# Rework of the one-hot double buffering, the PSUM placement of the second layer, and the order of work across the engines in the DLRM tower kernel

A Trainium2 kernel in raw Bass, reviewed for correctness before it was run.

## The reference

~~~python
import numpy as np
import jax
import jax.numpy as jnp
def _softmax(x, axis=-1):
    return jax.nn.softmax(x, axis=axis)
def _gelu(x):
    return jax.nn.gelu(x, approximate=True)
def _silu(x):
    return jax.nn.silu(x)
def _sigmoid(x):
    return jax.nn.sigmoid(x)
def _layernorm(x, axis=-1, eps=1e-05):
    m = jnp.mean(x, axis=axis, keepdims=True)
    v = jnp.var(x, axis=axis, keepdims=True)
    return (x - m) / jnp.sqrt(v + eps)
def _scatter_add(tgt, idx, src, axis=0):
    return tgt.at[idx].add(src)
def _segment_sum(src, seg, n):
    return jax.ops.segment_sum(src, seg, n)
kernel_name = 'mk_dlrm_tower_d1_rec_r8_39d510'
def setup_inputs(seed: int=0):
    np.random.seed(seed)
    _w = jnp.asarray
    def _rec_inputs():
        import jax
        import jax.numpy as jnp
        _tk = jax.random.key(seed)
        ids = jnp.stack([jax.random.randint(jax.random.fold_in(_tk, 200 + f), (512,), 0, v, jnp.int32) for f, v in enumerate([1250, 1000, 1000, 125000, 1250, 12500, 1250, 12500, 1250, 1250, 1250, 1250, 1000, 1000, 1000, 12500, 1250, 1250, 1000, 1000, 1250, 12500, 12500, 12500, 1000, 1000])], axis=1)
        tbl_0 = 0.05 * jax.random.normal(jax.random.fold_in(_tk, 500 + 0), (1250, 128), jnp.float32)
        tbl_1 = 0.05 * jax.random.normal(jax.random.fold_in(_tk, 500 + 1), (1000, 128), jnp.float32)
        tbl_2 = 0.05 * jax.random.normal(jax.random.fold_in(_tk, 500 + 2), (1000, 128), jnp.float32)
        tbl_3 = 0.05 * jax.random.normal(jax.random.fold_in(_tk, 500 + 3), (125000, 128), jnp.float32)
        tbl_4 = 0.05 * jax.random.normal(jax.random.fold_in(_tk, 500 + 4), (1250, 128), jnp.float32)
        tbl_5 = 0.05 * jax.random.normal(jax.random.fold_in(_tk, 500 + 5), (12500, 128), jnp.float32)
        tbl_6 = 0.05 * jax.random.normal(jax.random.fold_in(_tk, 500 + 6), (1250, 128), jnp.float32)
        tbl_7 = 0.05 * jax.random.normal(jax.random.fold_in(_tk, 500 + 7), (12500, 128), jnp.float32)
        tbl_8 = 0.05 * jax.random.normal(jax.random.fold_in(_tk, 500 + 8), (1250, 128), jnp.float32)
        tbl_9 = 0.05 * jax.random.normal(jax.random.fold_in(_tk, 500 + 9), (1250, 128), jnp.float32)
        tbl_10 = 0.05 * jax.random.normal(jax.random.fold_in(_tk, 500 + 10), (1250, 128), jnp.float32)
        tbl_11 = 0.05 * jax.random.normal(jax.random.fold_in(_tk, 500 + 11), (1250, 128), jnp.float32)
        tbl_12 = 0.05 * jax.random.normal(jax.random.fold_in(_tk, 500 + 12), (1000, 128), jnp.float32)
        tbl_13 = 0.05 * jax.random.normal(jax.random.fold_in(_tk, 500 + 13), (1000, 128), jnp.float32)
        tbl_14 = 0.05 * jax.random.normal(jax.random.fold_in(_tk, 500 + 14), (1000, 128), jnp.float32)
        tbl_15 = 0.05 * jax.random.normal(jax.random.fold_in(_tk, 500 + 15), (12500, 128), jnp.float32)
        tbl_16 = 0.05 * jax.random.normal(jax.random.fold_in(_tk, 500 + 16), (1250, 128), jnp.float32)
        tbl_17 = 0.05 * jax.random.normal(jax.random.fold_in(_tk, 500 + 17), (1250, 128), jnp.float32)
        tbl_18 = 0.05 * jax.random.normal(jax.random.fold_in(_tk, 500 + 18), (1000, 128), jnp.float32)
        tbl_19 = 0.05 * jax.random.normal(jax.random.fold_in(_tk, 500 + 19), (1000, 128), jnp.float32)
        tbl_20 = 0.05 * jax.random.normal(jax.random.fold_in(_tk, 500 + 20), (1250, 128), jnp.float32)
        tbl_21 = 0.05 * jax.random.normal(jax.random.fold_in(_tk, 500 + 21), (12500, 128), jnp.float32)
        tbl_22 = 0.05 * jax.random.normal(jax.random.fold_in(_tk, 500 + 22), (12500, 128), jnp.float32)
        tbl_23 = 0.05 * jax.random.normal(jax.random.fold_in(_tk, 500 + 23), (12500, 128), jnp.float32)
        tbl_24 = 0.05 * jax.random.normal(jax.random.fold_in(_tk, 500 + 24), (1000, 128), jnp.float32)
        tbl_25 = 0.05 * jax.random.normal(jax.random.fold_in(_tk, 500 + 25), (1000, 128), jnp.float32)
        _rk = jax.random.fold_in(_tk, 7)
        r_dense_features = -0.000520686 + 1.00062 * jax.random.normal(jax.random.fold_in(_rk, 101), (512, 128), jnp.float32)
        W_top1 = 0.0405887 * jax.random.normal(jax.random.fold_in(_tk, 801), (607, 512), jnp.float32)
        W_top2 = 0.0441942 * jax.random.normal(jax.random.fold_in(_tk, 802), (512, 256), jnp.float32)
        W_top3 = 0.0625 * jax.random.normal(jax.random.fold_in(_tk, 803), (256, 1), jnp.float32)
        b_top1 = jnp.zeros((512,), jnp.float32)
        b_top2 = jnp.zeros((256,), jnp.float32)
        return (r_dense_features, ids, tbl_0, tbl_1, tbl_2, tbl_3, tbl_4, tbl_5, tbl_6, tbl_7, tbl_8, tbl_9, tbl_10, tbl_11, tbl_12, tbl_13, tbl_14, tbl_15, tbl_16, tbl_17, tbl_18, tbl_19, tbl_20, tbl_21, tbl_22, tbl_23, tbl_24, tbl_25, W_top1, b_top1, W_top2, b_top2, W_top3)
    r_dense_features, ids, tbl_0, tbl_1, tbl_2, tbl_3, tbl_4, tbl_5, tbl_6, tbl_7, tbl_8, tbl_9, tbl_10, tbl_11, tbl_12, tbl_13, tbl_14, tbl_15, tbl_16, tbl_17, tbl_18, tbl_19, tbl_20, tbl_21, tbl_22, tbl_23, tbl_24, tbl_25, W_top1, b_top1, W_top2, b_top2, W_top3 = _rec_inputs()
    def _L0_rec_setup():
        import jax, jax.numpy as jnp
        import numpy as np
        NUM_SPARSE = 26
        EMBED_DIM = 128
        BATCH = 2048
        key = jax.random.key(seed)
        k1, k2 = jax.random.split(key)
        dense_features = jax.random.normal(k1, (BATCH, EMBED_DIM), dtype=jnp.float32)
        sparse_features = jax.random.normal(k2, (BATCH, NUM_SPARSE, EMBED_DIM), dtype=jnp.float32)
        return {'dense_features': dense_features, 'sparse_features': sparse_features}
    _L0_rec_all = _L0_rec_setup()
    _L0_rec_in = {k: v for k, v in _L0_rec_all.items() if k in ()}
    del _L0_rec_all
    return {'r_dense_features': r_dense_features, 'ids': ids, 'tbl_0': tbl_0, 'tbl_1': tbl_1, 'tbl_2': tbl_2, 'tbl_3': tbl_3, 'tbl_4': tbl_4, 'tbl_5': tbl_5, 'tbl_6': tbl_6, 'tbl_7': tbl_7, 'tbl_8': tbl_8, 'tbl_9': tbl_9, 'tbl_10': tbl_10, 'tbl_11': tbl_11, 'tbl_12': tbl_12, 'tbl_13': tbl_13, 'tbl_14': tbl_14, 'tbl_15': tbl_15, 'tbl_16': tbl_16, 'tbl_17': tbl_17, 'tbl_18': tbl_18, 'tbl_19': tbl_19, 'tbl_20': tbl_20, 'tbl_21': tbl_21, 'tbl_22': tbl_22, 'tbl_23': tbl_23, 'tbl_24': tbl_24, 'tbl_25': tbl_25, 'W_top1': W_top1, 'b_top1': b_top1, 'W_top2': W_top2, 'b_top2': b_top2, 'W_top3': W_top3}
def reference(r_dense_features, ids, tbl_0, tbl_1, tbl_2, tbl_3, tbl_4, tbl_5, tbl_6, tbl_7, tbl_8, tbl_9, tbl_10, tbl_11, tbl_12, tbl_13, tbl_14, tbl_15, tbl_16, tbl_17, tbl_18, tbl_19, tbl_20, tbl_21, tbl_22, tbl_23, tbl_24, tbl_25, W_top1, b_top1, W_top2, b_top2, W_top3):
    import jax
    import jax.numpy as jnp
    def _L0_rec_ref(dense_features, sparse_features):
        import jax, jax.numpy as jnp
        import numpy as np
        NUM_SPARSE = 26
        EMBED_DIM = 128
        BATCH = 2048
        F = NUM_SPARSE + 1
        combined = jnp.concatenate([dense_features[:, None, :], sparse_features], axis=1)
        interactions = jnp.einsum('bfd,bgd->bfg', combined, combined)
        iu, ju = jnp.triu_indices(F, k=1)
        interactions_flat = interactions[:, iu, ju]
        return jnp.concatenate([dense_features, interactions_flat], axis=1)
    e = jnp.stack([tbl_0[ids[:, 0]], tbl_1[ids[:, 1]], tbl_2[ids[:, 2]], tbl_3[ids[:, 3]], tbl_4[ids[:, 4]], tbl_5[ids[:, 5]], tbl_6[ids[:, 6]], tbl_7[ids[:, 7]], tbl_8[ids[:, 8]], tbl_9[ids[:, 9]], tbl_10[ids[:, 10]], tbl_11[ids[:, 11]], tbl_12[ids[:, 12]], tbl_13[ids[:, 13]], tbl_14[ids[:, 14]], tbl_15[ids[:, 15]], tbl_16[ids[:, 16]], tbl_17[ids[:, 17]], tbl_18[ids[:, 18]], tbl_19[ids[:, 19]], tbl_20[ids[:, 20]], tbl_21[ids[:, 21]], tbl_22[ids[:, 22]], tbl_23[ids[:, 23]], tbl_24[ids[:, 24]], tbl_25[ids[:, 25]]], axis=1)
    z = _L0_rec_ref(r_dense_features, e)
    z = z.reshape(z.shape[0], -1)
    h = jnp.concatenate([z, r_dense_features], axis=1)
    h = jnp.maximum(h @ W_top1 + b_top1, 0.0)
    h = jnp.maximum(h @ W_top2 + b_top2, 0.0)
    y = h @ W_top3
    return y
_drawn_inputs = setup_inputs
def setup_inputs(seed=0):
    import zlib
    import numpy as np
    out = dict(_drawn_inputs(seed))
    spreads = {'b_top1': (0.0, 0.1), 'b_top2': (0.0, 0.1)}
    factors = {}
    for name, (base, spread) in spreads.items():
        noise = np.random.default_rng([zlib.crc32(name.encode()), seed]).standard_normal(out[name].shape)
        drawn = base * np.exp(spread * noise) if base else spread * noise
        out[name] = jnp.asarray(drawn.astype(out[name].dtype))
    for name, factor in factors.items():
        out[name] = (out[name] * factor).astype(out[name].dtype)
    return out
~~~

## The kernel before

This version passed the check below.

~~~python
from contextlib import ExitStack
import concourse.bass as bass
from concourse import mybir
F32 = mybir.dt.float32
F32R = mybir.dt.float32r
I32 = mybir.dt.int32
U32 = mybir.dt.uint32
ALU = mybir.AluOpType
ACT = mybir.ActivationFunctionType
def bass_dlrm_tower(nc, ids, dense, tables, small_ids, small_tables, w1_pairs, w1_dense, w2, params, out):
    P = 128
    B, D = dense.shape
    NT = len(tables)
    NL = len(small_tables)
    NP = NL // 2
    F = NT + NL + 1
    TILES = B // P
    LAST = TILES - 1
    SLOT = 32
    NS = P // SLOT
    NQ = P // NS
    HALF = (F - 1) // 2
    KP = w1_pairs.shape[0]
    NKP = w1_pairs.shape[1]
    H1 = w1_pairs.shape[2]
    H2 = w2.shape[2]
    J1, J2 = H1 // P, H2 // P
    GF = 4
    groups = [list(range(a, min(a + GF, NT))) for a in range(0, NT, GF)]
    NG = len(groups)
    QC = 8
    NCH = NQ // QC
    QB = NQ // 2
    KR = 125
    LK = [small_tables[2 * p].shape[0] // KR for p in range(NP)]
    LKMAX = max(LK)
    kinds = sorted(set(LK))
    OH = 3
    ROWS = 3
    WARM, WARM_ON = 4, 6
    NJ = 1 + NL
    ACT_AT = [6, 3] + [1] * (NP - 2)
    assert all(small_tables[i].shape[0] == LK[i // 2] * KR for i in range(NL))
    def onehots_before(p):
        return sum(k - 1 for k in LK[:p])
    def parts_through(p):
        return 4 + 2 * p
    with ExitStack() as ctx:
        def sb(name, shape, dt=F32):
            return ctx.enter_context(nc.sbuf_tensor(name, shape, dt))
        def psum(name, shape):
            return ctx.enter_context(nc.psum_tensor(name, shape, F32))
        def sem(name):
            return ctx.enter_context(nc.semaphore(name))
        ids_sb = sb("ids_sb", [P, TILES, NT], I32)
        x_sb = sb("x_sb", [P, TILES, D])
        rows = sb("rows", [P, ROWS, NT, D])
        small_ids_sb = sb("small_ids_sb", [NL, B], I32)
        small_ids_r = sb("small_ids_r", [NL, B], F32R)
        select = sb("select", [NL, NL], F32R)
        ids_all = sb("ids_all", [P, 2, 2, B])
        featL = sb("featL", [P, TILES, NJ, P])
        table_sb = sb("table_sb", [P, 2, 2, LKMAX, D])
        table_hi = sb("table_hi", [P, 2, 2, LKMAX, D], F32R)
        table_lo = sb("table_lo", [P, 2, 2, LKMAX, D], F32R)
        onehot = sb("onehot", [P, OH, 2, B], F32R)
        onehot_act = sb("onehot_act", [P, 2, B], F32R)
        distance = sb("distance", [P, 2, B])
        row_no_i = sb("row_no_i", [P, len(kinds), LKMAX], I32)
        row_no = sb("row_no", [P, len(kinds), LKMAX])
        neg_row_no = sb("neg_row_no", [P, len(kinds), LKMAX])
        one = sb("one", [P, 1])
        ident = sb("ident", [P, P])
        featT = sb("featT", [P, 2, NQ, NS, SLOT])
        gramT = sb("gramT", [P, F + HALF, SLOT])
        pairs = sb("pairs", [P, 2, F, HALF])
        pairsT = sb("pairsT", [P, 2, NKP, P])
        w1p_sb = sb("w1p_sb", [P, NKP, H1])
        w1d_sb = sb("w1d_sb", [P, 2, H1])
        w2_sb = sb("w2_sb", [P, J1, H2])
        par_sb = sb("par_sb", [P, J1 + J2 + J2])
        h1T = sb("h1T", [P, 2, J1, P])
        h2T = sb("h2T", [P, 2, J2, P])
        y_sb = sb("y_sb", [1, P, TILES])
        w1x = w1d_sb[:, 0, :]
        tr_ps = psum("tr_ps", [P, 2, GF, P])
        gram_ps = psum("gram_ps", [P, 2, 2, 512])
        mlp_ps = psum("mlp_ps", [P, 2, 512])
        ids_in, small_ids_in, x_in = sem("ids_in"), sem("small_ids_in"), sem("x_in")
        w1p_in, w1d_in, w2_in, par_in = sem("w1p_in"), sem("w1d_in"), sem("w2_in"), sem("par_in")
        rows_in = [[sem(f"rows_in_{t}_{g}") for g in range(NG)] for t in range(TILES)]
        first_in = [sem(f"first_in_{n}") for n in range(4)]
        table_in = [None, None] + [sem(f"table_in_{i}") for i in range(2, NL)]
        ident_zero, ident_ready, pad_zero = sem("ident_zero"), sem("ident_ready"), sem("pad_zero")
        iota_done, row_no_ready, one_ready = sem("iota_done"), sem("row_no_ready"), sem("one_ready")
        select_ready, small_ids_cast = sem("select_ready"), sem("small_ids_cast")
        ids_spread, ids_ready, ids_ready_dve = sem("ids_spread"), sem("ids_ready"), sem("ids_ready_dve")
        hi_ready, lo_ready = sem("hi_ready"), sem("lo_ready")
        onehot_made, onehot_used = sem("onehot_made"), sem("onehot_used")
        distance_made, act_onehot_made = sem("distance_made"), sem("act_onehot_made")
        act_onehot_used = sem("act_onehot_used")
        lookup_stored, joined = sem("lookup_stored"), sem("joined")
        x_turned, x_stored, w1x_ready = sem("x_turned"), sem("x_stored"), sem("w1x_ready")
        tr_done, tr_stored = sem("tr_done"), sem("tr_stored")
        gram_done, gramT_ready = sem("gram_done"), sem("gramT_ready")
        pairs_ready, pairsT_done, pairsT_ready = sem("pairs_ready"), sem("pairsT_done"), sem("pairsT_ready")
        h1_done, h1_ready = sem("h1_done"), sem("h1_ready")
        h2_done, h2_ready = sem("h2_done"), sem("h2_ready")
        y_done, y_ready, y_out = sem("y_done"), sem("y_ready"), sem("y_out")
        def h1_block(t, j):
            if t == LAST:
                return (tr_ps[:, 0, 0, :], tr_ps[:, 1, 0, :], gram_ps[:, 0, 0, 0:P], gram_ps[:, 0, 1, 0:P])[j]
            return mlp_ps[:, j % 2, (j // 2) * P:(j // 2 + 1) * P]
        def pairs_block(t, c):
            if t == LAST:
                return (mlp_ps[0:KP, 1, 0:P], gram_ps[0:KP, 1, 0, 0:P], gram_ps[0:KP, 1, 1, 0:P])[c]
            return gram_ps[0:KP, t % 2, 0, c * P:(c + 1) * P]
        def y_block(t):
            return gram_ps[0:1, t % 2, 1, 0:P]
        def turn(t, g):
            return t * NG + g
        block = ctx.enter_context(nc.Block())
        PARTS = (slice(0, KR // 16 * 16), slice(KR // 16 * 16, KR))
        @block.sync
        def _(sp):
            def first_half(h, m):
                k = LK[0] // 2
                src = small_tables[m].rearrange("(p k) d -> p k d", p=KR)
                for part in PARTS:
                    sp.dma_start(table_sb[part, 0, m, h * k:(h + 1) * k, :],
                                 src[part, h * k:(h + 1) * k, :]).then_inc(first_in[2 * h + m], 16)
            def table(i):
                p = i // 2
                if p >= 2:
                    sp.wait_ge(lo_ready, parts_through(p - 2))
                src = small_tables[i].rearrange("(p k) d -> p k d", p=KR)
                for part in PARTS:
                    sp.dma_start(table_sb[part, p % 2, i % 2, 0:LK[p], :], src[part]).then_inc(table_in[i], 16)
            sp.dma_start(ids_sb[:, :, :], ids.rearrange("(p t) f -> p t f", t=TILES)).then_inc(ids_in, 16)
            sp.dma_start(small_ids_sb[:, :], small_ids).then_inc(small_ids_in, 16)
            for h in range(2):
                for m in range(2):
                    first_half(h, m)
            table(2)
            table(3)
            sp.dma_start(x_sb[:, :, :], dense.rearrange("(p t) d -> p t d", t=TILES)).then_inc(x_in, 16)
            for i in range(4, NL):
                table(i)
            sp.dma_start(par_sb[:, :], params).then_inc(par_in, 16)
            sp.dma_start(w1d_sb[:, :, :], w1_dense).then_inc(w1d_in, 16)
            sp.dma_start(w1p_sb[0:KP, :, :], w1_pairs).then_inc(w1p_in, 16)
            sp.dma_start(w2_sb[:, :, :], w2).then_inc(w2_in, 16)
            sp.wait_ge(y_ready, TILES)
            sp.dma_start(out.rearrange("(a p t) o -> a p (t o)", a=1, t=TILES), y_sb[:, :, :]).then_inc(y_out, 16)
            sp.wait_ge(y_out, 16)
        @block.gpsimd
        def _(pool):
            nc.gpsimd.memset(ident[:, :], 0.0).then_inc(ident_zero, 1)
            pool.wait_ge(ident_zero, 1)
            nc.gpsimd.affine_select(out=ident[:, :], in_=ident[:, :], compare_op=ALU.not_equal, fill=1.0,
                                    base=0, pattern=[[-1, P]], channel_multiplier=1).then_inc(ident_ready, 1)
            for m, n in enumerate(kinds):
                last = nc.gpsimd.iota(row_no_i[:, m, :], pattern=[[1, LKMAX]], base=0, channel_multiplier=n)
            last.then_inc(iota_done, 1)
            pool.wait_ge(ids_in, 16)
            for t in range(TILES):
                for g, fs in enumerate(groups):
                    if t >= ROWS:
                        pool.wait_ge(tr_done, turn(t - ROWS, g) + 1)
                    for f in fs:
                        pool.indirect_dma_start(
                            out=rows[:, t % ROWS, f, :], out_offset=None, in_=tables[f][:, :],
                            in_offset=bass.IndirectOffsetOnAxis(ap=ids_sb[:, t, f:f + 1].bitcast(U32), axis=0),
                        ).then_inc(rows_in[t][g], 16)
        @block.scalar
        def _(act):
            def first_high(h, m):
                k = LK[0] // 2
                act.wait_ge(first_in[2 * h + m], 32)
                nc.scalar.copy(table_hi[0:KR, 0, m, h * k:(h + 1) * k, :],
                               table_sb[0:KR, 0, m, h * k:(h + 1) * k, :]).then_inc(hi_ready, 1)
            def high_part(p, m):
                act.wait_ge(table_in[2 * p + m], 32)
                if p >= 2:
                    act.wait_ge(onehot_used, onehots_before(p - 1))
                nc.scalar.copy(table_hi[0:KR, p % 2, m, 0:LK[p], :],
                               table_sb[0:KR, p % 2, m, 0:LK[p], :]).then_inc(hi_ready, 1)
            def spread_ids(p):
                act.wait_ge(ids_spread, p + 1)
                if p >= 2:
                    act.wait_ge(onehot_used, onehots_before(p - 1))
                nc.scalar.copy(ids_all[0:KR, p % 2, :, :], mlp_ps[0:KR, :, :]).then_inc(ids_ready, 1)
            def last_onehot(p):
                k, kind = LK[p] - 1, kinds.index(LK[p])
                act.wait_ge(ids_ready, p + 1)
                if p >= 1:
                    act.wait_ge(act_onehot_used, p)
                nc.scalar.activation(distance[0:KR, :, :], ids_all[0:KR, p % 2, :, :], ACT.Abs,
                                     bias=neg_row_no[0:KR, kind, k:k + 1]).then_inc(distance_made, 1)
                act.wait_ge(distance_made, p + 1)
                nc.scalar.activation(onehot_act[0:KR, :, :], distance[0:KR, :, :], ACT.Relu, scale=-1.0,
                                     bias=one[0:KR, :]).then_inc(act_onehot_made, 1)
            def store_lookups(p):
                act.wait_ge(onehot_used, onehots_before(p + 1))
                for m in range(2):
                    nc.scalar.copy(featL[:, :, 1 + 2 * p + m, :],
                                   gram_ps[:, p % 2, m, :].rearrange("d (t p) -> d t p", t=TILES)).then_inc(lookup_stored, 1)
            def features(t, g):
                n = turn(t, g)
                fs = groups[g]
                act.wait_ge(tr_done, n + 1)
                if t >= 2 and g == 0:
                    act.wait_ge(gram_done, NCH * (t - 1))
                dst = featT[:, t % 2, :, :, NJ + fs[0]:NJ + fs[-1] + 1].rearrange("d q s f -> d f s q")
                src = tr_ps[:, n % 2, 0:len(fs), :].rearrange("d f (s q) -> d f s q", s=NS)
                nc.scalar.copy(dst, src).then_inc(tr_stored, 1)
            def hidden1(t, js):
                if t >= 2 and js[0] == 0:
                    act.wait_ge(h2_done, J2 * (t - 1))
                for j in js:
                    act.wait_ge(h1_done, t * J1 + j + 1)
                    nc.scalar.activation(h1T[:, t % 2, j, :], h1_block(t, j), ACT.Relu,
                                         bias=par_sb[:, j:j + 1]).then_inc(h1_ready, 1)
            def hidden2(t):
                if t >= 2:
                    act.wait_ge(y_done, t - 1)
                for j in range(J2):
                    act.wait_ge(h2_done, t * J2 + j + 1)
                    nc.scalar.activation(h2T[:, t % 2, j, :], mlp_ps[:, j, 0:P], ACT.Relu,
                                         bias=par_sb[:, J1 + j:J1 + j + 1]).then_inc(h2_ready, 1)
            def result(t):
                act.wait_ge(y_done, t + 1)
                nc.scalar.copy(y_sb[0:1, :, t], y_block(t)).then_inc(y_ready, 1)
            act.wait_ge(ids_spread, 1)
            nc.scalar.copy(ids_all[0:KR, 0, 0, :], mlp_ps[0:KR, 0, :]).then_inc(ids_ready, 1)
            for h in range(2):
                for m in range(2):
                    first_high(h, m)
            act.wait_ge(ids_ready_dve, 1)
            act.wait_ge(row_no_ready, 2)
            act.wait_ge(one_ready, 1)
            last_onehot(0)
            for p in range(NP):
                if p + 1 < NP:
                    high_part(p + 1, 0)
                    high_part(p + 1, 1)
                    spread_ids(p + 1)
                    last_onehot(p + 1)
                if p == 1:
                    act.wait_ge(x_turned, 1)
                    nc.scalar.copy(featL[:, :, 0, :], tr_ps[:, 0, :, :]).then_inc(x_stored, 1)
                if p >= 1:
                    store_lookups(p - 1)
                if p == NP - 1:
                    for g in range(NG):
                        features(0, g)
            store_lookups(NP - 1)
            act.wait_ge(par_in, 16)
            for g in range(NG):
                features(1, g)
            hidden1(0, (0, 1, 2, 3))
            hidden2(0)
            features(2, 0)
            result(0)
            hidden1(1, (0, 1))
            features(2, 1)
            hidden1(1, (2, 3))
            features(2, 2)
            hidden2(1)
            features(2, 3)
            result(1)
            features(3, 0)
            hidden1(2, (0, 1))
            features(3, 1)
            hidden1(2, (2, 3))
            hidden2(2)
            features(3, 2)
            result(2)
            features(3, 3)
            hidden1(3, (0, 1, 2, 3))
            hidden2(3)
            result(3)
        @block.vector
        def _(dve):
            def first_low(h, m):
                k = LK[0] // 2
                part = (slice(0, KR), 0, m, slice(h * k, (h + 1) * k))
                dve.wait_ge(hi_ready, 2 * h + m + 1)
                nc.vector.tensor_tensor(table_lo[part], table_sb[part], table_hi[part].bitcast(F32),
                                        ALU.subtract).then_inc(lo_ready, 1)
            def low_part(p, m):
                part = (slice(0, KR), p % 2, m, slice(0, LK[p]))
                dve.wait_ge(hi_ready, parts_through(p - 1) + m + 1)
                if p >= 2:
                    dve.wait_ge(onehot_used, onehots_before(p - 1))
                nc.vector.tensor_tensor(table_lo[part], table_sb[part], table_hi[part].bitcast(F32),
                                        ALU.subtract).then_inc(lo_ready, 1)
            def onehots(p, k):
                n = onehots_before(p) + k
                if n >= OH:
                    dve.wait_ge(onehot_used, n - OH + 1)
                nc.vector.tensor_scalar(onehot[0:KR, n % OH, :, :], ids_all[0:KR, p % 2, :, :],
                                        row_no[0:KR, kinds.index(LK[p]), k:k + 1], None,
                                        ALU.is_equal).then_inc(onehot_made, 1)
            def arrange_pairs(t):
                dve.wait_ge(gram_done, NCH * (t + 1))
                src = gram_ps[:, t % 2, :, 0:QB * F].rearrange("p b (q g) -> p g b q", g=F)
                nc.vector.transpose(gramT[:, 0:F, :].rearrange("p g (b q) -> p g b q", b=2), src).then_inc(gramT_ready, 1)
                dve.wait_ge(gramT_ready, 2 * t + 1)
                if t >= 2:
                    dve.wait_ge(pairsT_done, NKP * (t - 1))
                flat = gramT[:, :, :].rearrange("p g f -> p (g f)")
                FC = F // NKP
                for c in range(NKP):
                    if c > 0:
                        dve.wait_ge(gramT_ready, 2 * t + 2)
                    diag = bass.AP(flat.tensor, flat.offset + SLOT + c * FC * (SLOT + 1),
                                   [list(flat.ap[0]), [SLOT + 1, FC], [SLOT, HALF]])
                    nc.vector.tensor_copy(pairs[:, t % 2, c * FC:(c + 1) * FC, :], diag).then_inc(pairs_ready, 1)
                    if c == 0:
                        nc.vector.transpose(gramT[:, F:F + HALF, :].rearrange("p g (b q) -> p g b q", b=2),
                                            src[:, 0:HALF]).then_inc(gramT_ready, 1)
            def pairs_turned(t):
                if t >= 2:
                    dve.wait_ge(h1_done, J1 * (t - 1))
                for c in range(NKP):
                    dve.wait_ge(pairsT_done, NKP * t + (c + 1 if t == LAST else NKP))
                    nc.vector.tensor_copy(pairsT[0:KP, t % 2, c, :], pairs_block(t, c)).then_inc(pairsT_ready, 1)
            def join(t, fs, tables_stored):
                dve.wait_ge(x_stored, 1)
                dve.wait_ge(lookup_stored, tables_stored)
                if t >= 2:
                    dve.wait_ge(gram_done, NCH * (t - 1))
                dst = featT[:, t % 2, :, :, fs].rearrange("d q s f -> d f s q")
                nc.vector.tensor_copy(dst, featL[:, t, fs, :].rearrange("d f (s q) -> d f s q", s=NS)).then_inc(joined, 1)
            nc.vector.memset(one[:, :], 1.0).then_inc(one_ready, 1)
            nc.vector.memset(featT[:, :, :, :, F:SLOT], 0.0).then_inc(pad_zero, 1)
            dve.wait_ge(ident_ready, 1)
            nc.vector.tensor_copy(select[:, :], ident[0:NL, 0:NL]).then_inc(select_ready, 1)
            dve.wait_ge(iota_done, 1)
            nc.vector.tensor_copy(row_no[:, :, :], row_no_i[:, :, :]).then_inc(row_no_ready, 1)
            nc.vector.tensor_scalar(neg_row_no[:, :, :], row_no_i[:, :, :], -1.0, None,
                                    ALU.mult).then_inc(row_no_ready, 1)
            dve.wait_ge(small_ids_in, 16)
            nc.vector.tensor_copy(small_ids_r[:, :], small_ids_sb[:, :]).then_inc(small_ids_cast, 1)
            dve.wait_ge(ids_spread, 1)
            nc.vector.tensor_copy(ids_all[0:KR, 0, 1, :], mlp_ps[0:KR, 1, :]).then_inc(ids_ready_dve, 1)
            dve.wait_ge(ids_ready_dve, 1)
            dve.wait_ge(ids_ready, 1)
            dve.wait_ge(row_no_ready, 2)
            onehots(0, 0)
            first_low(0, 0)
            first_low(0, 1)
            onehots(0, 1)
            onehots(0, 2)
            first_low(1, 0)
            first_low(1, 1)
            for p in range(NP):
                if p >= 1:
                    dve.wait_ge(ids_ready, p + 1)
                for k in range(3 if p == 0 else 0, LK[p] - 1):
                    if p + 1 < NP and k in (3, 5):
                        low_part(p + 1, (k - 3) // 2)
                    onehots(p, k)
            join(0, slice(0, NJ - 2), NL - 2)
            join(0, slice(NJ - 2, NJ), NL)
            join(1, slice(0, NJ), NL)
            dve.wait_ge(w1d_in, 16)
            nc.vector.tensor_tensor(w1x, w1d_sb[:, 0, :], w1d_sb[:, 1, :], ALU.add).then_inc(w1x_ready, 1)
            arrange_pairs(0)
            pairs_turned(0)
            join(2, slice(0, NJ), NL)
            arrange_pairs(1)
            pairs_turned(1)
            join(3, slice(0, NJ), NL)
            arrange_pairs(2)
            pairs_turned(2)
            arrange_pairs(3)
            pairs_turned(3)
        @block.tensor
        def _(pe):
            def spread(p):
                if p >= 1:
                    pe.wait_ge(ids_ready, p)
                if p == 1:
                    pe.wait_ge(ids_ready_dve, 1)
                for m in range(2):
                    one_table = select[:, 2 * p + m:2 * p + m + 1]
                    every_row = bass.AP(one_table.tensor, one_table.offset, [list(one_table.ap[0]), [0, KR]])
                    last = nc.tensor.matmul(mlp_ps[0:KR, m, :], every_row, small_ids_r[:, :], start=True, stop=True)
                last.then_inc(ids_spread, 1)
            def product(p, m, part, k, rows_of_k, start=False, stop=False):
                return nc.tensor.matmul(gram_ps[:, p % 2, m, :], part[0:KR, p % 2, m, k, :], rows_of_k[0:KR, m, :],
                                        start=start, stop=stop)
            def lookups(p, k, first, stop):
                if k < LK[p] - 1:
                    n = onehots_before(p) + k
                    pe.wait_ge(onehot_made, n + 1)
                    rows_of_k = onehot[:, n % OH, :, :]
                else:
                    pe.wait_ge(act_onehot_made, p + 1)
                    rows_of_k = onehot_act[:, :, :]
                if p == 0:
                    h = k // (LK[0] // 2)
                    for m in range(2):
                        pe.wait_ge(hi_ready, 2 * h + m + 1)
                        product(p, m, table_hi, k, rows_of_k, start=first)
                    for m in range(2):
                        pe.wait_ge(lo_ready, 2 * h + m + 1)
                        last = product(p, m, table_lo, k, rows_of_k, stop=stop)
                else:
                    for m in range(2):
                        if first:
                            pe.wait_ge(hi_ready, parts_through(p - 1) + m + 1)
                            pe.wait_ge(lo_ready, parts_through(p - 1) + m + 1)
                        product(p, m, table_hi, k, rows_of_k, start=first)
                        last = product(p, m, table_lo, k, rows_of_k, stop=stop)
                if k == LK[p] - 1:
                    last.then_inc(act_onehot_used, 1)
                else:
                    last.then_inc(onehot_used, 1)
            def turn_features(t, g):
                n = turn(t, g)
                pe.wait_ge(rows_in[t][g], 16 * len(groups[g]))
                if n >= 2:
                    pe.wait_ge(tr_stored, n - 1)
                for i, f in enumerate(groups[g]):
                    last = nc.tensor.transpose(tr_ps[:, n % 2, i, :], rows[:, t % ROWS, f, :], ident[:, :])
                last.then_inc(tr_done, 1)
            def gram(t, cs=range(NCH)):
                if cs[0] == 0:
                    pe.wait_ge(joined, t + 2)
                    pe.wait_ge(tr_stored, turn(t, NG - 1) + 1)
                    if t >= 2:
                        pe.wait_ge(pairsT_ready, NKP * (t - 1))
                        pe.wait_ge(y_ready, t - 1)
                for c in cs:
                    for q in range(c * QC, (c + 1) * QC):
                        for s in range(NS):
                            own = featT[:, t % 2, q, s, :]
                            last = nc.tensor.matmul(gram_ps[SLOT * s:SLOT * (s + 1), t % 2, q // QB,
                                                            (q % QB) * F:(q % QB + 1) * F],
                                                    own, own[:, 0:F], start=True, stop=True)
                    last.then_inc(gram_done, 1)
            def turn_pairs(t):
                pe.wait_ge(gramT_ready, 2 * (t + 1))
                flat = pairs[:, t % 2, :, :].rearrange("p f k -> p (f k)")
                for c in range(NKP):
                    pe.wait_ge(pairs_ready, NKP * t + c + 1)
                    nc.tensor.transpose(pairs_block(t, c), flat[:, c * KP:(c + 1) * KP],
                                        ident[:, :]).then_inc(pairsT_done, 1)
            def layer1_dense(t, j):
                nc.tensor.matmul(h1_block(t, j), w1x[:, j * P:(j + 1) * P], featL[:, t, 0, :], start=True, stop=False)
            def layer1_pairs(t, j, c):
                last = nc.tensor.matmul(h1_block(t, j), w1p_sb[0:KP, c, j * P:(j + 1) * P],
                                        pairsT[0:KP, t % 2, c, :], start=False, stop=(c == NKP - 1))
                if c == NKP - 1:
                    last.then_inc(h1_done, 1)
            def layer1(t, js):
                if js[0] == 0:
                    pe.wait_ge(pairsT_ready, NKP * (t + 1))
                    if t >= 1:
                        pe.wait_ge(h2_ready, J2 * t)
                for j in js:
                    if j >= 2:
                        pe.wait_ge(h1_ready, t * J1 + j - 1)
                    layer1_dense(t, j)
                    for c in range(NKP):
                        layer1_pairs(t, j, c)
            def layer1_last(t):
                for c in range(NKP):
                    pe.wait_ge(pairsT_ready, NKP * t + c + 1)
                    for j in range(J1):
                        layer1_pairs(t, j, c)
            def layer2_product(t, j, c):
                last = nc.tensor.matmul(mlp_ps[:, j, 0:P], w2_sb[:, c, j * P:(j + 1) * P],
                                        h1T[:, t % 2, c, :], start=(c == 0), stop=(c == J1 - 1))
                if c == J1 - 1:
                    last.then_inc(h2_done, 1)
            def layer2(t):
                for j in range(J2):
                    pe.wait_ge(h1_ready, t * J1 + J1 - 1 + j)
                    for c in range(J1):
                        if j == 0 and c == J1 - 1:
                            pe.wait_ge(h1_ready, (t + 1) * J1)
                        layer2_product(t, j, c)
            def layer2_last(t):
                pe.wait_ge(h2_ready, J2 * t)
                for c in range(J1):
                    pe.wait_ge(h1_ready, t * J1 + c + 1)
                    for j in range(J2):
                        layer2_product(t, j, c)
            def layer3(t):
                for c in range(J2):
                    pe.wait_ge(h2_ready, t * J2 + c + 1)
                    last = nc.tensor.matmul(y_block(t), par_sb[:, J1 + J2 + c:J1 + J2 + c + 1],
                                            h2T[:, t % 2, c, :], start=(c == 0), stop=(c == J2 - 1))
                last.then_inc(y_done, 1)
            pe.wait_ge(ident_ready, 1)
            for i in range(WARM):
                nc.tensor.matmul(gram_ps[:, 1, 1, 0:P], ident[:, :], ident[:, :], start=True, stop=True)
            pe.wait_ge(select_ready, 1)
            pe.wait_ge(small_ids_cast, 1)
            spread(0)
            for i in range(WARM_ON):
                nc.tensor.matmul(gram_ps[:, 1, 1, 0:P], ident[:, :], ident[:, :], start=True, stop=True)
            for p in range(NP):
                if p >= 2:
                    pe.wait_ge(lookup_stored, 2 * (p - 1))
                chunks = list(range(LK[p] - 1))
                chunks.insert(ACT_AT[p], LK[p] - 1)
                for i, k in enumerate(chunks):
                    if i == 1 and p + 1 < NP:
                        spread(p + 1)
                    if p == 1 and i == 2:
                        pe.wait_ge(x_in, 16)
                        for t in range(TILES):
                            last = nc.tensor.transpose(tr_ps[:, 0, t, :], x_sb[:, t, :], ident[:, :])
                        last.then_inc(x_turned, 1)
                    if p == NP - 1 and i % 2 == 0 and i // 2 < NG:
                        if i == 0:
                            pe.wait_ge(x_stored, 1)
                        turn_features(0, i // 2)
                    lookups(p, k, first=(i == 0), stop=(i == LK[p] - 1))
            pe.wait_ge(pad_zero, 1)
            pe.wait_ge(lookup_stored, NL)
            gram(0)
            for g in range(NG):
                turn_features(1, g)
            turn_pairs(0)
            gram(1)
            pe.wait_ge(w1x_ready, 1)
            pe.wait_ge(w1p_in, 16)
            pe.wait_ge(w2_in, 16)
            pe.wait_ge(par_in, 16)
            layer1(0, (0, 1, 2, 3))
            turn_pairs(1)
            layer2(0)
            turn_features(2, 0)
            layer3(0)
            layer1(1, (0, 1))
            turn_features(2, 1)
            layer1(1, (2, 3))
            turn_features(2, 2)
            layer2(1)
            turn_features(2, 3)
            layer3(1)
            gram(2)
            turn_features(3, 0)
            turn_pairs(2)
            layer1(2, (0, 1))
            turn_features(3, 1)
            layer1(2, (2, 3))
            layer2(2)
            turn_features(3, 2)
            layer3(2)
            turn_features(3, 3)
            gram(3)
            pe.wait_ge(pairsT_ready, NKP * LAST)
            pe.wait_ge(y_ready, LAST)
            for j in range(J1):
                layer1_dense(LAST, j)
            turn_pairs(LAST)
            layer1_last(LAST)
            layer2_last(LAST)
            layer3(LAST)
def kernel(**inputs):
    import numpy as np
    import concourse.bacc as bacc
    from concourse.bass_utils import run_bass_kernel_spmd
    P = 128
    NT = 26
    SMALL = (8, 4)
    F = NT + 1
    HALF = (F - 1) // 2
    D = inputs["r_dense_features"].shape[1]
    w1 = np.asarray(inputs["W_top1"])
    H1 = w1.shape[1]
    H2 = inputs["W_top2"].shape[1]
    size = [inputs[f"tbl_{f}"].shape[0] for f in range(NT)]
    small = [f for n, count in zip(sorted(set(size)), SMALL) for f in [f for f in range(NT) if size[f] == n][:count]]
    large = [f for f in range(NT) if f not in small]
    NL = len(small)
    slots = [0] + [1 + f for f in small + large]
    place = np.zeros((F, F), np.int64)
    iu, ju = np.triu_indices(F, k=1)
    place[iu, ju] = place[ju, iu] = D + np.arange(len(iu))
    order = np.array([place[slots[f], slots[(f + k) % F]] for f in range(F) for k in range(1, HALF + 1)])
    KP = F * HALF // 3
    w1_pairs = w1[order].reshape(3, KP, H1).transpose(1, 0, 2)
    w1_dense = np.stack([w1[0:D], w1[D + len(iu):]], axis=1)
    w2 = np.asarray(inputs["W_top2"]).reshape(-1, P, H2).transpose(1, 0, 2)
    params = np.concatenate([np.asarray(inputs[k]).reshape(-1, P).T for k in ("b_top1", "b_top2", "W_top3")], axis=1)
    ids = np.asarray(inputs["ids"])
    B = ids.shape[0]
    small_ids = ids[:, small].reshape(P, B // P, NL).transpose(2, 1, 0).reshape(NL, B)
    data = {"ids": ids[:, large], "small_ids": small_ids, "dense": inputs["r_dense_features"], "w1_pairs": w1_pairs,
            "w1_dense": w1_dense, "w2": w2, "params": params}
    data.update({f"tbl_{i}": inputs[f"tbl_{i}"] for i in range(NT)})
    nc = bacc.Bacc("TRN2", target_bir_lowering=False, num_devices=1)
    arrays, aps = {}, {}
    for name, a in data.items():
        a = np.ascontiguousarray(a)
        arrays[f"in_{name}"] = a
        aps[name] = nc.dram_tensor(f"in_{name}", a.shape, mybir.dt.from_np(a.dtype), kind="ExternalInput").ap()
    out = nc.dram_tensor("out_y", (B, 1), F32, kind="ExternalOutput").ap()
    bass_dlrm_tower(nc, aps["ids"], aps["dense"], [aps[f"tbl_{i}"] for i in large],
                    aps["small_ids"], [aps[f"tbl_{i}"] for i in small], aps["w1_pairs"], aps["w1_dense"], aps["w2"], aps["params"], out)
    r = run_bass_kernel_spmd(nc, [arrays], core_ids=[0])
    return r.results[0]["out_y"]
~~~

## The change

The change aims to shorten stalls between engines. The activation-made one-hot gets two slots, with the distance computed in place. The second id spread is copied out earlier, and the second pair's low parts move behind its first one-hots. The second layer's output moves from the `mlp_ps` banks into free columns of the gram banks, so the next tile's first layer no longer waits for `hidden2`. Feature transposes, gram chunks and layer calls are then interleaved more tightly on the tensor and scalar queues.

~~~diff
--- before.py
+++ after.py
@@ -38,9 +38,9 @@
     OH = 3
     ROWS = 3
     WARM, WARM_ON = 4, 6
     NJ = 1 + NL
-    ACT_AT = [6, 3] + [1] * (NP - 2)
+    ACT_AT = [6] + [3] * (NP - 1)
     assert all(small_tables[i].shape[0] == LK[i // 2] * KR for i in range(NL))
     def onehots_before(p):
         return sum(k - 1 for k in LK[:p])
     def parts_through(p):
@@ -63,10 +63,9 @@
         table_sb = sb("table_sb", [P, 2, 2, LKMAX, D])
         table_hi = sb("table_hi", [P, 2, 2, LKMAX, D], F32R)
         table_lo = sb("table_lo", [P, 2, 2, LKMAX, D], F32R)
         onehot = sb("onehot", [P, OH, 2, B], F32R)
-        onehot_act = sb("onehot_act", [P, 2, B], F32R)
-        distance = sb("distance", [P, 2, B])
+        onehot_act = sb("onehot_act", [P, 2, 2, B], F32R)
         row_no_i = sb("row_no_i", [P, len(kinds), LKMAX], I32)
         row_no = sb("row_no", [P, len(kinds), LKMAX])
         neg_row_no = sb("neg_row_no", [P, len(kinds), LKMAX])
         one = sb("one", [P, 1])
@@ -114,8 +113,12 @@
         def pairs_block(t, c):
             if t == LAST:
                 return (mlp_ps[0:KP, 1, 0:P], gram_ps[0:KP, 1, 0, 0:P], gram_ps[0:KP, 1, 1, 0:P])[c]
             return gram_ps[0:KP, t % 2, 0, c * P:(c + 1) * P]
+        def h2_block(t, j):
+            if t == LAST:
+                return mlp_ps[:, j, 0:P]
+            return (gram_ps[:, t % 2, 0, 3 * P:4 * P], gram_ps[:, t % 2, 1, P:2 * P])[j]
         def y_block(t):
             return gram_ps[0:1, t % 2, 1, 0:P]
         def turn(t, g):
             return t * NG + g
@@ -192,14 +195,15 @@
                 nc.scalar.copy(ids_all[0:KR, p % 2, :, :], mlp_ps[0:KR, :, :]).then_inc(ids_ready, 1)
             def last_onehot(p):
                 k, kind = LK[p] - 1, kinds.index(LK[p])
                 act.wait_ge(ids_ready, p + 1)
-                if p >= 1:
-                    act.wait_ge(act_onehot_used, p)
-                nc.scalar.activation(distance[0:KR, :, :], ids_all[0:KR, p % 2, :, :], ACT.Abs,
+                if p >= 2:
+                    act.wait_ge(act_onehot_used, p - 1)
+                distance = onehot_act[0:KR, p % 2, :, :]
+                nc.scalar.activation(distance, ids_all[0:KR, p % 2, :, :], ACT.Abs,
                                      bias=neg_row_no[0:KR, kind, k:k + 1]).then_inc(distance_made, 1)
                 act.wait_ge(distance_made, p + 1)
-                nc.scalar.activation(onehot_act[0:KR, :, :], distance[0:KR, :, :], ACT.Relu, scale=-1.0,
+                nc.scalar.activation(onehot_act[0:KR, p % 2, :, :], distance.bitcast(F32), ACT.Relu, scale=-1.0,
                                      bias=one[0:KR, :]).then_inc(act_onehot_made, 1)
             def store_lookups(p):
                 act.wait_ge(onehot_used, onehots_before(p + 1))
                 for m in range(2):
@@ -225,9 +229,9 @@
                 if t >= 2:
                     act.wait_ge(y_done, t - 1)
                 for j in range(J2):
                     act.wait_ge(h2_done, t * J2 + j + 1)
-                    nc.scalar.activation(h2T[:, t % 2, j, :], mlp_ps[:, j, 0:P], ACT.Relu,
+                    nc.scalar.activation(h2T[:, t % 2, j, :], h2_block(t, j), ACT.Relu,
                                          bias=par_sb[:, J1 + j:J1 + j + 1]).then_inc(h2_ready, 1)
             def result(t):
                 act.wait_ge(y_done, t + 1)
                 nc.scalar.copy(y_sb[0:1, :, t], y_block(t)).then_inc(y_ready, 1)
@@ -239,13 +243,15 @@
             act.wait_ge(ids_ready_dve, 1)
             act.wait_ge(row_no_ready, 2)
             act.wait_ge(one_ready, 1)
             last_onehot(0)
+            spread_ids(1)
             for p in range(NP):
                 if p + 1 < NP:
                     high_part(p + 1, 0)
                     high_part(p + 1, 1)
-                    spread_ids(p + 1)
+                    if p >= 1:
+                        spread_ids(p + 1)
                     last_onehot(p + 1)
                 if p == 1:
                     act.wait_ge(x_turned, 1)
                     nc.scalar.copy(featL[:, :, 0, :], tr_ps[:, 0, :, :]).then_inc(x_stored, 1)
@@ -258,26 +264,24 @@
             act.wait_ge(par_in, 16)
             for g in range(NG):
                 features(1, g)
             hidden1(0, (0, 1, 2, 3))
+            features(2, 0)
             hidden2(0)
-            features(2, 0)
+            features(2, 1)
+            hidden1(1, (0, 1, 2, 3))
             result(0)
-            hidden1(1, (0, 1))
-            features(2, 1)
-            hidden1(1, (2, 3))
             features(2, 2)
             hidden2(1)
             features(2, 3)
             result(1)
             features(3, 0)
-            hidden1(2, (0, 1))
             features(3, 1)
-            hidden1(2, (2, 3))
+            hidden1(2, (0, 1, 2, 3))
+            features(3, 2)
             hidden2(2)
-            features(3, 2)
+            features(3, 3)
             result(2)
-            features(3, 3)
             hidden1(3, (0, 1, 2, 3))
             hidden2(3)
             result(3)
         @block.vector
@@ -354,14 +358,17 @@
             onehots(0, 1)
             onehots(0, 2)
             first_low(1, 0)
             first_low(1, 1)
-            for p in range(NP):
-                if p >= 1:
-                    dve.wait_ge(ids_ready, p + 1)
-                for k in range(3 if p == 0 else 0, LK[p] - 1):
-                    if p + 1 < NP and k in (3, 5):
-                        low_part(p + 1, (k - 3) // 2)
+            for k in range(3, LK[0] - 1):
+                onehots(0, k)
+            for p in range(1, NP):
+                dve.wait_ge(ids_ready, p + 1)
+                for k in range(LK[p] - 1):
+                    if p == 1 and k in (2, 3):
+                        low_part(1, k - 2)
+                    if p + 1 < NP and k in (4, 6):
+                        low_part(p + 1, (k - 4) // 2)
                     onehots(p, k)
             join(0, slice(0, NJ - 2), NL - 2)
             join(0, slice(NJ - 2, NJ), NL)
             join(1, slice(0, NJ), NL)
@@ -398,9 +405,9 @@
                     pe.wait_ge(onehot_made, n + 1)
                     rows_of_k = onehot[:, n % OH, :, :]
                 else:
                     pe.wait_ge(act_onehot_made, p + 1)
-                    rows_of_k = onehot_act[:, :, :]
+                    rows_of_k = onehot_act[:, p % 2, :, :]
                 if p == 0:
                     h = k // (LK[0] // 2)
                     for m in range(2):
                         pe.wait_ge(hi_ready, 2 * h + m + 1)
@@ -458,12 +465,10 @@
                     last.then_inc(h1_done, 1)
             def layer1(t, js):
                 if js[0] == 0:
                     pe.wait_ge(pairsT_ready, NKP * (t + 1))
-                    if t >= 1:
-                        pe.wait_ge(h2_ready, J2 * t)
                 for j in js:
-                    if j >= 2:
+                    if t * J1 + j >= 2:
                         pe.wait_ge(h1_ready, t * J1 + j - 1)
                     layer1_dense(t, j)
                     for c in range(NKP):
                         layer1_pairs(t, j, c)
@@ -472,9 +477,9 @@
                     pe.wait_ge(pairsT_ready, NKP * t + c + 1)
                     for j in range(J1):
                         layer1_pairs(t, j, c)
             def layer2_product(t, j, c):
-                last = nc.tensor.matmul(mlp_ps[:, j, 0:P], w2_sb[:, c, j * P:(j + 1) * P],
+                last = nc.tensor.matmul(h2_block(t, j), w2_sb[:, c, j * P:(j + 1) * P],
                                         h1T[:, t % 2, c, :], start=(c == 0), stop=(c == J1 - 1))
                 if c == J1 - 1:
                     last.then_inc(h2_done, 1)
             def layer2(t):
@@ -484,9 +489,8 @@
                         if j == 0 and c == J1 - 1:
                             pe.wait_ge(h1_ready, (t + 1) * J1)
                         layer2_product(t, j, c)
             def layer2_last(t):
-                pe.wait_ge(h2_ready, J2 * t)
                 for c in range(J1):
                     pe.wait_ge(h1_ready, t * J1 + c + 1)
                     for j in range(J2):
                         layer2_product(t, j, c)
@@ -521,41 +525,44 @@
                         if i == 0:
                             pe.wait_ge(x_stored, 1)
                         turn_features(0, i // 2)
                     lookups(p, k, first=(i == 0), stop=(i == LK[p] - 1))
+            turn_features(1, 0)
+            turn_features(1, 1)
             pe.wait_ge(pad_zero, 1)
             pe.wait_ge(lookup_stored, NL)
-            gram(0)
-            for g in range(NG):
-                turn_features(1, g)
+            gram(0, (0, 1))
+            turn_features(1, 2)
+            gram(0, (2,))
+            turn_features(1, 3)
+            gram(0, (3,))
+            gram(1, (0, 1))
             turn_pairs(0)
-            gram(1)
+            gram(1, (2, 3))
             pe.wait_ge(w1x_ready, 1)
             pe.wait_ge(w1p_in, 16)
             pe.wait_ge(w2_in, 16)
             pe.wait_ge(par_in, 16)
             layer1(0, (0, 1, 2, 3))
             turn_pairs(1)
+            turn_features(2, 0)
             layer2(0)
-            turn_features(2, 0)
+            turn_features(2, 1)
+            layer1(1, (0, 1, 2, 3))
             layer3(0)
-            layer1(1, (0, 1))
-            turn_features(2, 1)
-            layer1(1, (2, 3))
             turn_features(2, 2)
             layer2(1)
             turn_features(2, 3)
             layer3(1)
             gram(2)
             turn_features(3, 0)
+            turn_features(3, 1)
             turn_pairs(2)
-            layer1(2, (0, 1))
-            turn_features(3, 1)
-            layer1(2, (2, 3))
+            layer1(2, (0, 1, 2, 3))
+            turn_features(3, 2)
             layer2(2)
-            turn_features(3, 2)
+            turn_features(3, 3)
             layer3(2)
-            turn_features(3, 3)
             gram(3)
             pe.wait_ge(pairsT_ready, NKP * LAST)
             pe.wait_ge(y_ready, LAST)
             for j in range(J1):
~~~

## The check

The check is the build for the chip, then a run in the instruction-level simulator with its race detector on. The run must end, and the outputs must be finite and agree with the reference within bounds. The ways it can end:

A. it passes
B. a data race: two accesses to the same memory (SBUF, PSUM or DRAM) that nothing orders, a PSUM bank conflict among them
C. a semaphore race: a wait that different increments can meet, or an increment or clear that is not ordered with a wait and can change what the wait sees
D. deadlock or hang: instructions wait on each other for ever, whether the build finds the cycle, the simulator stops, or the run times out
E. NaN or inf turns up in an output or on the way
F. wrong values: finite, but they differ from the reference by more than the check allows
G. a read of memory that was never written or still holds another tile's data, or an access out of bounds
H. the build refuses the kernel: no space, an operand or instruction that the hardware rules do not allow, or a check of the builder such as low-precision accumulation
I. the chip stops the program with an error

## The review, before the run

Sizes: NL=12, NP=6, LK=[8,8,8,8,10,10], NG=4, NCH=4, NKP=3, J1=4, J2=2, TILES=4. `tr_ps` fills two PSUM banks, `gram_ps` four (written (parity, half) below) and `mlp_ps` two.

**One-hot on ScalarE: safe.** Slot `p % 2` is rewritten after `act_onehot_used >= p-1`, so pair p-2 has been consumed. Relu reads the Abs result after `distance_made >= p+1`. Distances stay below 1250, a range the float32r ids already carry, and rounding cannot turn a nonzero distance into zero. SBUF use is unchanged. In every `chunks` list the ACT chunk precedes the last DVE chunk, so `onehot_used` still covers the table slots.

**Early `spread_ids(1)`: safe.** It writes fresh slot 1 and needs only `ids_spread >= 2`, which PE gives after its first chunk of pair 0.

**Low parts: safe.** PE's first chunk of pair 1 needs `lo_ready >= 6`. DVE produces that before `onehots(1, 3)`, the first call that needs `onehot_used >= 8`. For later pairs, k = 4 and 6 both lie inside `range(LK[p] - 1)`.

**Queue order: no cycle found.**
- `turn_features(1, 2)` needs `tr_stored >= 5`, and `turn_features(1, 3)` needs 6. ACT reaches both after `store_lookups(5)`.
- `gram(1, (0, 1))` needs 8, after all four tile-1 feature copies.
- `layer1(1)` needs `h1_ready` 3, 4, 5, 6. The last two come after `hidden2(0)` on ACT, and `layer2(0)` has already been issued by then.
- Tile 3 needs `tr_stored` 11 to 14, all met in order.

**`mlp_ps`: safe.** With h2 gone, `layer1` waits `h1_ready >= t*J1 + j - 1`, so the same bank's previous h1 block has been read. For the last tile, `y_ready >= 3` covers the removed wait in `layer2_last`.

**h2 columns: disjoint.** Pair blocks use columns 0:384 of the first gram bank, h2 block 0 uses 384:512, y uses 0:128 of the second bank and h2 block 1 uses 128:256. Gram data is dead once `gramT_ready` has been waited on. `pairsT_ready` precedes `layer2`, and `gram(t+2)` waits `y_ready`. No accumulation groups interleave in a bank.

**Least trusted: `layer3` against `hidden2` in the second gram bank.** `h2_block(t, 1)` is `gram_ps[:, t % 2, 1, P:2 * P]`, and `y_block(t)` is `gram_ps[0:1, t % 2, 1, 0:P]`. They share a bank, and partition 0 as well. `layer3` starts with `pe.wait_ge(h2_ready, t * J2 + c + 1)`. For c=0 that requires only ACT's j=0 activation to have finished. ACT then goes straight to j=1, reading the bank PE is about to write.

- t=0: `layer3(0)` follows `layer1(1, (0, 1, 2, 3))`. That call waits `h1_ready >= 5`, which comes after all of `hidden2(0)`. Ordered.
- t=1: only `turn_features(2, 3)` lies between `layer2(1)` and `layer3(1)`. It waits `tr_stored >= 10`, i.e. `features(2, 1)`, which precedes `hidden2(1)` on ACT. The c=0 matmul waits `h2_ready >= 3`; the bank (1,1) read is the activation that raises it to 4. Nothing orders the two.
- t=2: `turn_features(3, 3)` waits `tr_stored >= 14`, i.e. `features(3, 1)`, again before `hidden2(2)`. The c=0 matmul waits 5 where 6 is needed, in bank (0,1).

Both sides are released by the same `h2_ready` increment, so real overlap is likely. The Trainium skill's PSUM page says a TensorE write and a ScalarE read in one bank and quadrant collide even at disjoint columns. Before the change h2 lived in `mlp_ps`, so this early start was harmless. Other waits here already respect banks, such as the `h1_ready` wait for j>=2 and the all-NKP wait in `pairs_turned`. Waiting for `(t + 1) * J2` before c=0, or placing y in another bank, would close the hole.

If disjoint columns were not counted as a conflict, the values would still be right, and the version would pass.

Chances: A 0.15, B 0.78, C 0.01, D 0.02, E 0.005, F 0.015, G 0.005, H 0.01, I 0.005.

Forecast: B.

## The result

The version failed with a data race.

~~~text
PsumBankConflict: PSUM bank conflict (core 0): Activation READ(gram_ps) and the earlier PE WRITE(gram_ps) both use PSUM bank 5, partitions 0-31, and nothing orders them: the earlier instruction is PE instruction #589 and engine Activation is only synchronized with PE instructions through #586. Two engines may not access one 2048-byte PSUM bank within the same 32-partition quadrant at the same time, reads included and whether or not their bytes overlap (here partitions 0-0 on PE and 0-127 on Activation): the bank is one single-ported RAM per partition and the hardware does not arbitrate. On trn2 the NEFF runs to completion and NRT reports TRAINIUM_NC_ERROR_TYPE_PSUM_COLLISION (NRT_EXEC_COMPLETED_WITH_ERR, code 1004), a colliding read can return corrupted data and a colliding Activation or DVE write is mostly dropped; measured for every pairing of a PE write, an Activation read or write and a DVE read or write in one block, clean across quadrants and across banks. Order the two with a semaphore wait, or put them on different banks. (neuron-cc's scheduler fences such pairs, in a pass concourse does not run; Tile serializes the accesses to each PSUM bank.)
Prior Instruction I-1475 :  PE Matmult wait:S[h2_ready]>=3 out=[dt.float32@gram_ps_set+1536:[[2048, 1], [1, 128]]] in=[dt.float32@h2T_set+256:[[512, 128], [1, 128]], dt.float32@par_sb_set+6:[[8, 128], [1, 1]]] start_tensor_calc=True stop_tensor_calc=False tile_size=(128, 32) tile_position=(0, 0) 
Current Instruction I-434 : ACT Activation wait:S[h2_done]>=4 out=[dt.float32@h2T_set+384:[[512, 128], [1, 128]]] in=[dt.float32@gram_ps_set+1664:[[2048, 128], [1, 128]], dt.float32@par_sb_set+5:[[8, 128], [1, 1]], 1, 0] func=ActivationFunctionType.Relu  update:S[h2_ready]++1
~~~

## The repair

A later version passed the same check. Against the failing version:

~~~diff
--- before.py
+++ after.py
@@ -119,7 +119,7 @@
                 return mlp_ps[:, j, 0:P]
             return (gram_ps[:, t % 2, 0, 3 * P:4 * P], gram_ps[:, t % 2, 1, P:2 * P])[j]
         def y_block(t):
-            return gram_ps[0:1, t % 2, 1, 0:P]
+            return gram_ps[0:1, t % 2, 0, 0:P]
         def turn(t, g):
             return t * NG + g
         block = ctx.enter_context(nc.Block())
~~~

## Why

**The fault.** The change moves the second layer's output out of `mlp_ps`. For every tile but the last, `h2_block` returns `(gram_ps[:, t % 2, 0, 3 * P:4 * P], gram_ps[:, t % 2, 1, P:2 * P])[j]`. The third layer's output stays at `gram_ps[0:1, t % 2, 1, 0:P]`. So for one tile the j=1 half of h2 and y occupy the same bank, in neighbouring columns, and both include partition 0.

`layer3` begins its first matmul after `pe.wait_ge(h2_ready, t * J2 + c + 1)`. At c=0 that covers only the j=0 activation of `hidden2`. The j=1 activation may still be reading its block when PE writes y. In the earlier version h2 lay in `mlp_ps`, so this early start met no reader in y's bank.

**The message.** PE waits `S[h2_ready]>=3`, which is 1*2 + 0 + 1, so t=1 and c=0. Its output at offset 1536 is 1*1024 + 1*512, which is `y_block(1)`. The activation waits `S[h2_done]>=4`, which is 1*2 + 1 + 1, so t=1 and j=1. Its input at offset 1664 is 1536 + 128, which is `h2_block(1, 1)`. With `tr_ps` in banks 0 and 1 and `gram_ps` in 2 to 5, both fall in bank 5, as reported. The activation raises `h2_ready` to 4, one more than PE waited for.

No other wait closes the gap. Between `layer2(1)` and `layer3(1)` PE runs only `turn_features(2, 3)`. That waits `tr_stored` >= 10, which `features(2, 1)` satisfies, and ACT runs that before `hidden2(1)`. In the other direction the activation waits only on `h2_done`, raised by `layer2`. That agrees with the tool's statement that Activation is synchronized with PE through #586 while the write is #589.

**Other trips.** At t=0 the order exists: `layer1(1, (0, 1, 2, 3))` stands before `layer3(0)` and waits `h1_ready` >= 5. ACT reaches that count only after `hidden2(0)`. At t=2 the code has the same hole: the c=0 matmul waits 5 where 6 is needed, and `turn_features(3, 3)` waits on ACT for `tr_stored` >= 14, which `features(3, 1)` satisfies before `hidden2(2)`. The tool printed no message for that trip, so it rests on the code. At the last tile h2 is in `mlp_ps` and there is no clash.

**The repair.** Its single changed line makes y `gram_ps[0:1, t % 2, 0, 0:P]`. The existing wait then fits the layout. At tiles 0 to 2 the `hidden2` read in y's new bank is that of `h2_block(t, 0)`, and `h2_ready` >= 2t + 1 says exactly that it has finished. The j=1 read is in the other bank.

The new columns are free. They held `pairs_block(t, 0)`, or at the last tile `pairs_block(t, 1)`, and the first layer has already waited for those copies through `pairsT_ready`. `gram(t + 2)` waits for `y_ready` before it writes the bank again. The last tile's `h1_block` 2, which uses y's columns of tile 2, follows `pe.wait_ge(y_ready, LAST)`. This is a cure and not a silencing: the two unordered accesses no longer share a bank, at t=1 or at t=2. The repaired version passed.

Keeping the old `y_block` and waiting for `(t + 1) * J2` before c=0 should also order the pair, at the cost of a later start (not run). The evidence does not show how far the two instructions would overlap in time on hardware.

## On a chip

The fault could do harm on a chip: the PSUM page of the Trainium skill reports that a TensorE write and a ScalarE read in one bank and quadrant raise a collision error even at disjoint columns, and that the read mostly returns wrong data, which here could corrupt elements of `h2T` within partitions 0-31. This rests on that page and the tool message; whether these two instructions would really overlap in this kernel is not shown.

## The review in hindsight

The review found the fault and chose the right letter. The deciding step was to set the wait of the first `layer3` matmul against the new home of h2: "For c=0 that requires only ACT's j=0 activation to have finished." It then went through the trips and closed t=0 with `h1_ready >= 5`. It left t=1 open with "The c=0 matmul waits `h2_ready >= 3`; the bank (1,1) read is the activation that raises it to 4". The message names exactly that pair. Its second suggestion, "placing y in another bank", is what the repair did.

One sentence is loose: "Both sides are released by the same `h2_ready` increment". Only PE waits on `h2_ready`. The j=1 activation waits on `h2_done` >= 4 and otherwise simply follows j=0 in ACT's queue. That affects the guess about overlap in time, not the missing order.

## What to carry to other kernels

When a PSUM block moves to a bank that already has another user, list every reader and writer of that bank and check each pair across engines; disjoint columns do not separate them. A wait that lets a consumer start after the first of several pieces may have been correct for the old layout and must be counted again for the new one. Check every trip separately, because unrelated work in between can order one tile and leave the next open.
